# A change to a kernel

A Trainium2 kernel in Tile for eight cores. Each change is traced through the code before it is run; then its result is given, and at the end why.

## The reference

~~~python
import numpy as np
import jax
import jax.numpy as jnp
def _softmax(x, axis=-1):
    return jax.nn.softmax(x, axis=axis)
def _gelu(x):
    return jax.nn.gelu(x, approximate=True)
def _silu(x):
    return jax.nn.silu(x)
def _sigmoid(x):
    return jax.nn.sigmoid(x)
def _layernorm(x, axis=-1, eps=1e-05):
    m = jnp.mean(x, axis=axis, keepdims=True)
    v = jnp.var(x, axis=axis, keepdims=True)
    return (x - m) / jnp.sqrt(v + eps)
def _scatter_add(tgt, idx, src, axis=0):
    return tgt.at[idx].add(src)
def _segment_sum(src, seg, n):
    return jax.ops.segment_sum(src, seg, n)
kernel_name = 'mk_rec_standalone_d1_rec_r8_2b2dd8'
def setup_float32(seed: int=0):
    np.random.seed(seed)
    _w = jnp.asarray
    def _rec_inputs():
        import jax
        import jax.numpy as jnp
        _rk = jax.random.key(0)
        r_features = jax.random.uniform(jax.random.fold_in(_rk, 1), (1024, 2, 5128), jnp.float32, 0.0, 1)
        r_stm = 0.00782532 + 1.00527 * jax.random.normal(jax.random.fold_in(_rk, 2), (1024, 2, 1), jnp.float32)
        return (r_features, r_stm)
    r_features, r_stm = _rec_inputs()
    def _L0_rec_setup():
        import jax, jax.numpy as jnp
        import numpy as np
        B, P, NUM_FEATURES, M = (512, 2, 5128, 512)
        key = jax.random.key(0)
        ks = jax.random.split(key, 8)
        return {'features': jax.random.uniform(ks[0], (B, P, NUM_FEATURES), dtype=jnp.float32), 'stm': jax.random.normal(ks[1], (B, P, 1), dtype=jnp.float32), 'W_ft': jax.random.normal(ks[2], (M, NUM_FEATURES), dtype=jnp.float32) * 0.01, 'b_ft': jax.random.normal(ks[3], (M,), dtype=jnp.float32) * 0.01, 'W1': jax.random.normal(ks[4], (32, 2 * M), dtype=jnp.float32) * 0.05, 'b1': jax.random.normal(ks[5], (32,), dtype=jnp.float32) * 0.05, 'W2': jax.random.normal(ks[6], (1, 32), dtype=jnp.float32) * 0.1, 'b2': jax.random.normal(ks[7], (1,), dtype=jnp.float32) * 0.1}
    _L0_rec_all = _L0_rec_setup()
    _L0_rec_in = {k: v for k, v in _L0_rec_all.items() if k in ('W_ft', 'b_ft', 'W1', 'b1', 'W2', 'b2')}
    del _L0_rec_all
    return {'r_features': r_features, 'r_stm': r_stm, 'L0_rec_W_ft': _L0_rec_in['W_ft'], 'L0_rec_b_ft': _L0_rec_in['b_ft'], 'L0_rec_W1': _L0_rec_in['W1'], 'L0_rec_b1': _L0_rec_in['b1'], 'L0_rec_W2': _L0_rec_in['W2'], 'L0_rec_b2': _L0_rec_in['b2']}
def reference_float32(r_features, r_stm, L0_rec_W_ft, L0_rec_b_ft, L0_rec_W1, L0_rec_b1, L0_rec_W2, L0_rec_b2):
    import jax
    import jax.numpy as jnp
    def _L0_rec_ref(features, stm, W_ft, b_ft, W1, b1, W2, b2):
        import jax, jax.numpy as jnp
        import numpy as np
        B, P, NUM_FEATURES, M = (512, 2, 5128, 512)
        w = jnp.einsum('bpf,mf->bpm', features, W_ft) + b_ft
        accumulator = stm * w
        l1_x = jnp.clip(accumulator, 0.0, 1.0).reshape(features.shape[0], -1)
        l2_x = jnp.clip(l1_x @ W1.T + b1, 0.0, 1.0)
        return l2_x @ W2.T + b2
    y = _L0_rec_ref(r_features, r_stm, L0_rec_W_ft, L0_rec_b_ft, L0_rec_W1, L0_rec_b1, L0_rec_W2, L0_rec_b2)
    return y
_drawn_inputs = setup_float32
def setup_float32(seed=0):
    import zlib
    import numpy as np
    out = dict(_drawn_inputs(seed))
    spreads = {}
    factors = {'L0_rec_b_ft': 2.797}
    for name, (base, spread) in spreads.items():
        noise = np.random.default_rng([zlib.crc32(name.encode()), seed]).standard_normal(out[name].shape)
        drawn = base * np.exp(spread * noise) if base else spread * noise
        out[name] = jnp.asarray(drawn.astype(out[name].dtype))
    for name, factor in factors.items():
        out[name] = (out[name] * factor).astype(out[name].dtype)
    return out
def setup_inputs():
    return {k: jnp.asarray(v).astype(jnp.bfloat16) for k, v in setup_float32(0).items()}
def reference(**inputs):
    out = reference_float32(**{k: v.astype(jnp.float32) for k, v in inputs.items()})
    return jax.tree.map(lambda v: v.astype(jnp.bfloat16), out)
~~~

## The kernel

This version passes the check below.

~~~python
import contextlib
from concourse import bass, mybir
from concourse.replica_groups import get_hbm_peer
ALU = mybir.AluOpType
AF = mybir.ActivationFunctionType
BF = mybir.dt.bfloat16
F32 = mybir.dt.float32
ET = mybir.EngineType
HALF = 256
K = 2564
KS = 256
KREM = 4
BLK = 64
KN = KS + KREM
KQ = (K - KN) // 4
CHUNKS = (4, 5)
WPARTS = ((0, 1), (1, 1), (2, 1), (3, 1)), ((0, 2), (2, 2))
def input_shard_spec():
    pair = ("core_a", "core_b")
    return {"r_features": (pair, None, "hbm"), "r_stm": (pair, None, None), "L0_rec_W_ft": (None, "hbm")}
def kernel(tc, ins, outs):
    nc = tc.nc
    F = ins["r_features"][:, :, :].rearrange("b p k -> (b p) k")
    W = ins["L0_rec_W_ft"]
    Wg = W[:, :].rearrange("(g r) k -> r g k", r=32)
    W1 = ins["L0_rec_W1"]
    with tc.sbuf_pool(name="sb", bufs=1) as sb, tc.psum_pool(name="ps", bufs=1) as ps:
        accs = [ps.tile([128, 2, HALF], F32, name=f"accs{h}") for h in range(2)]
        acck = [ps.tile([128, HALF], F32, name=f"acck{m}") for m in range(4)]
        tps = [ps.tile([128, HALF], F32, name=f"tps{i}") for i in range(2)]
        cols = [slice(0, 192), slice(192, 256)]
        last_k = [acck[3][:, 0:192], tps[1][:, 0:64]]
        warm = sb.tile([128, 512], BF, name="warm")
        ident = sb.tile([128, 128], BF, name="ident")
        wn = sb.tile([128, 4, KN], BF, name="wn")
        fn = sb.tile([128, 4, KN], BF, name="fn")
        wnr = sb.tile([128, 2, 2, 2, 32], BF, name="wnr")
        fnr = sb.tile([128, 2, 128], BF, name="fnr")
        wnT = [[sb.tile([128, 256], BF, name=f"wnT{h}_{k}") for k in range(2)] for h in range(2)]
        fnT = [sb.tile([128, 2, 256], BF, name=f"fnT{k}") for k in range(2)]
        XF, XW, TF, TW = [], [], [], []
        for c, nb in enumerate(CHUNKS):
            spans = [(b, min(2, nb - b)) for b in range(0, nb, 2)]
            XF.append([sb.tile([128, 8, nb * BLK], BF, name=f"xf{c}_{h}") for h in range(2)])
            XW.append({(m, t): sb.tile([128, 4 * t, nb * BLK], BF, name=f"xw{c}_{m}") for m, t in WPARTS[c]})
            TF.append([[(b, n, sb.tile([128, n, 256, 2], BF, name=f"tf{c}_{h}_{b}"))
                        for b, n in (((0, 1), (1, 1), (2, 2)) if (c, h) == (0, 1) else spans)] for h in range(2)])
            TW.append([[(b, n, sb.tile([128, n, 128, 2], BF, name=f"tw{c}_{m}_{b}")) for b, n in (spans if c == 0 and m < 3 or m == 0 else [(0, nb)])] for m in range(4)])
        tr = sb.tile([128, 768], BF, name="tr")
        TS = [sb.tile([128, n, 256, 2], BF, name=f"ts{b}") for b, n, _ in TF[1][1]]
        x1 = sb.tile([128, 8, 32], BF, name="x1")
        t1 = sb.tile([128, 8, 32], BF, name="t1")
        stmb = sb.tile([128, HALF], BF, name="stmb")
        b1r = sb.tile([1, 32], BF, name="b1r")
        ones = sb.tile([1, 128], BF, name="ones")
        scr = sb.tile([1, 128], BF, name="scr")
        w2b = sb.tile([128, 33], BF, name="w2b")
        send = sb.tile([128, 4, HALF], BF, name="send")
        recvs = [sb.tile([128, HALF], BF, name=f"recvs{i}") for i in range(2)]
        recv = sb.tile([128, 4, HALF], BF, name="recv")
        z = [sb.tile([128, HALF], F32, name=f"z{m}") for m in range(4)]
        u = [send[:, 0, :]] + [sb.tile([128, HALF], BF, name=f"u{m}")[:] for m in range(1, 4)]
        l1x = [sb.tile([128, HALF], BF, name=f"l1x{m}") for m in range(4)]
        t1w = sb.tile([128, 8, 32], BF, name="t1w")
        one32 = sb.tile([128, 32], BF, name="one32")
        neg = sb.tile([128, 32], F32, name="neg")
        base = sb.tile([128, 2], F32, name="base")
        low = sb.tile([128, 1], F32, name="low")
        high = sb.tile([128, 32], F32, name="high")
        row = sb.tile([1, 1, 32], F32, name="row")
        rows2 = sb.tile([1, 2, 32], BF, name="rows2")
        prod = sb.tile([128, 32], F32, name="prod")
        col = sb.tile([128, 32], BF, name="col")
        mine = sb.tile([128, 32], BF, name="mine")
        every = sb.tile([4, 8, 32], BF, name="every")
        l1ps = tps[0][:, 0:32]
        order = {ET.PE, ET.DVE, ET.SP, ET.Activation}
        with (
            contextlib.ExitStack() as stack,
            nc.allow_non_contiguous_dma(reason="small parameter loads"),
        ):
            stack.enter_context(tc.manual_schedule(engines=order))
            nc.vector.memset(warm[:], 0.0)
            nc.gpsimd.memset(ident[:], 1.0)
            nc.gpsimd.affine_select(out=ident[:], in_=ident[:], compare_op=ALU.is_equal, fill=0.0, base=0,
                                    pattern=[[-1, 128]], channel_multiplier=1)
            nc.vector.memset(fnr[:], 0.0)
            nc.vector.memset(wnr[:], 0.0)
            nc.vector.memset(tr[:, 0:256], 0.5)
            def load_w(eng, c, part, c0, n, qs=range(4)):
                m, t = part
                for q in qs:
                    s = KN + KQ * q + c0
                    eng.dma_start(out=XW[c][part][32 * q:32 * q + 32, :, :], in_=Wg[:, 4 * m:4 * (m + t), s:s + n])
            def load_f(c, h, c0, n):
                src = F[bass.ds(offs[h], HALF), :].rearrange("(g r) k -> r g k", r=32)
                for q in range(4):
                    s = KN + KQ * q + c0
                    nc.sync.dma_start(out=XF[c][h][32 * q:32 * q + 32, :, :], in_=src[:, :, s:s + n])
            def natural(x):
                return x[:, 0:KN].rearrange("(t p) k -> p t k", p=128)
            for t in range(2):
                nc.scalar.dma_start(out=fn[:, 2 * t:2 * t + 2, 0:KN], in_=natural(F[256 * t:256 * t + 256, :]))
            for eng, t in ((nc.gpsimd, 0), (nc.scalar, 2)):
                eng.dma_start(out=wn[:, t:t + 2, 0:KN], in_=natural(W[128 * t:128 * t + 256, :]))
            vpar = nc.vector.snap(nc.vector.partition_id() % 2)
            slots = [nc.vector.snap(256 - vpar * 256), nc.vector.snap(vpar * 256)]
            gslots = [nc.vector.snap(64 - vpar * 64), nc.vector.snap(vpar * 64)]
            n = CHUNKS[0] * BLK
            par = nc.sync.snap(nc.sync.partition_id() % 2)
            offs = [nc.sync.snap(HALF - par * HALF), nc.sync.snap(par * HALF)]
            load_w(nc.scalar, 0, (0, 1), 0, n, (2, 3))
            nc.scalar.copy(scr[:], ident[0:1, :])
            for part in WPARTS[0]:
                load_w(nc.gpsimd, 0, part, 0, n, (0, 1))
                if part[0] == 0:
                    nc.gpsimd.dma_start(out=tr[:].rearrange("(q r) n -> q r n", q=4)[:, KREM, 256:768],
                                        in_=ins["L0_rec_b_ft"][:].unsqueeze(0).to_broadcast([4, 512]))
            nc.gpsimd.dma_start(out=w2b[:, 0:32], in_=ins["L0_rec_W2"][:, :].to_broadcast([128, 32]))
            nc.gpsimd.dma_start(out=w2b[:, 32:33], in_=ins["L0_rec_b2"][:].unsqueeze(1).to_broadcast([128, 1]))
            nc.gpsimd.dma_start(out=b1r[:], in_=ins["L0_rec_b1"][:].unsqueeze(0))
            for q in (0,):
                nc.gpsimd.dma_start(out=x1[32 * q:32 * q + 32, :, :], in_=W1[:, :].rearrange("j (t f) -> j t f", t=8)[:, :, 32 * q:32 * q + 32])
            nc.gpsimd.memset(ones[:], 1.0)
            nc.gpsimd.memset(one32[:], 1.0)
            nc.gpsimd.memset(col[:], 0.0)
            load_f(0, 0, 0, n)
            for part in WPARTS[0][1:]:
                load_w(nc.sync, 0, part, 0, n, (2, 3))
            load_f(0, 1, 0, n)
            c0, n = n, CHUNKS[1] * BLK
            load_f(1, 0, c0, n)
            stm = ins["r_stm"][:, :, :].rearrange("b p o -> o (b p)")
            for part in WPARTS[1]:
                load_w(nc.sync, 1, part, c0, n)
                if part[0] == 0:
                    nc.sync.dma_start(out=stmb[:], in_=stm[:, bass.ds(offs[1], HALF)].to_broadcast([128, HALF]))
            for q in range(1, 4):
                nc.sync.dma_start(out=x1[32 * q:32 * q + 32, :, :], in_=W1[:, :].rearrange("j (t f) -> j t f", t=8)[:, :, 32 * q:32 * q + 32])
            load_f(1, 1, c0, n)
            started = [set(), set()]
            def mm_s(m, lhsT, rhs):
                h = m // 2
                nc.tensor.matmul(accs[h][:, m % 2, :], lhsT=lhsT, rhs=rhs, start=not started[0] & {h}, stop=False, skip_group_check=True)
                started[0].add(h)
            def mm_k(m, lhsT, rhs, last=False):
                if m == 3:
                    for acc, c in zip(last_k, cols):
                        nc.tensor.matmul(acc, lhsT=lhsT, rhs=rhs[:, c], start=m not in started[1], stop=last, skip_group_check=True)
                    started[1].add(m)
                    return
                nc.tensor.matmul(acck[m][:], lhsT=lhsT, rhs=rhs, start=m not in started[1], stop=last, skip_group_check=True)
                started[1].add(m)
            def flip_pe(banks, src, h, dsts):
                for kt in range(2):
                    off = 256 * kt if len(banks) == 1 else 0
                    out = banks[kt % len(banks)].bitcast(BF)[:, off:off + 256]
                    for t in range(2):
                        nc.tensor.transpose(out[:, 128 * t:128 * t + 128], src[:, 2 * h + t, 128 * kt:128 * kt + 128], ident[:])
                    if len(banks) == 2:
                        nc.vector.tensor_copy(dsts[kt], out)
                if len(banks) == 1:
                    for kt in range(2):
                        nc.vector.tensor_copy(dsts[kt], banks[0].bitcast(BF)[:, 256 * kt:256 * kt + 256])
            def flip_w(banks, h):
                flip_pe(banks, wn, h, [t[:] for t in wnT[h]])
            def flip_f(banks, h):
                flip_pe(banks, fn, h, [t[:].rearrange("p s r -> p (s r)")[:, bass.ds(slots[h], 256)] for t in fnT])
            def flip_rem(bank, src, t):
                nc.tensor.transpose(bank.bitcast(BF)[:, 128 * t:128 * t + 128],
                                    src[:, t], ident[:])
            def spread_f(h):
                nc.vector.tensor_copy(fnr[:, :, bass.ds(gslots[h], 64)].rearrange("p i (g k) -> p i g k", g=2)[:, :, :, 0:KREM],
                                      fn[:, 2 * h:2 * h + 2, KS:KN].unsqueeze(2).to_broadcast([128, 2, 2, KREM]))
            def idle(n):
                for i in range(n):
                    nc.tensor.matmul(acck[3][:], lhsT=warm[:, 0:128], rhs=warm[:, 0:256], start=True, stop=True)
            def flip(dst, src, b, n):
                s = src[:, :, b * BLK:(b + n) * BLK].bitcast(F32).rearrange("p g (b r) -> p b g r", b=n)
                d = dst[:].rearrange("p b n two -> p b (n two)").bitcast(F32).rearrange("p b (g r) -> p b g r", r=32)
                nc.vector.transpose(d, s)
            def mm_nat(mm, h, m):
                for kt in range(2):
                    mm(m, wnT[m // 2][kt][:, 128 * (m % 2):128 * (m % 2) + 128], fnT[kt][:, h, :])
            def flips_w(c, m, spans=slice(None)):
                (first, t), = [p for p in WPARTS[c] if p[0] <= m < p[0] + p[1]]
                flips(TW[c][m][spans], XW[c][first, t][:, 4 * (m - first):4 * (m - first) + 4, :])
            def flips(dst, src):
                for b, n, t in dst:
                    flip(t, src, b, n)
            idle(9)
            for h in range(2):
                spread_f(h)
            flip_f([t[:] for t in acck[0:2]], 0)
            flip_f([t[:] for t in acck[2:4]], 1)
            for i in range(2):
                flip_rem(accs[0][:].rearrange("p a b -> p (a b)"), fnr, i)
            for i in range(2):
                nc.scalar.copy(wnr[:, i, :, :, 0:KREM], wn[:, i:4:2, KS:KN].unsqueeze(1).to_broadcast([128, 2, 2, KREM]))
            flip_w([t[:] for t in tps], 0)
            for q in range(4):
                nc.scalar.copy(tr[32 * q:32 * q + KREM, 0:256],
                               accs[0][32 * q:32 * q + KREM].rearrange("p a b -> p (a b)").bitcast(BF)[:, 0:256])
            flip_w([accs[1][:].rearrange("p a b -> p (a b)")], 1)
            for m in range(2):
                mm_nat(mm_k, 1, m)
            for i in range(2):
                flip_rem(tps[0][:], wnr[:].rearrange("p i f g k -> p i (f g k)"), i)
            for q in range(4):
                nc.scalar.copy(tr[32 * q:32 * q + KREM, 256 + 256 * (q % 2):512 + 256 * (q % 2)], tps[0][32 * q:32 * q + KREM].bitcast(BF)[:, 0:256])
            for m in range(2, 4):
                mm_nat(mm_k, 1, m)
            for m in range(4):
                mm_nat(mm_s, 0, m)
            def block(tiles, b):
                return next(t[:, b - b0] for b0, n, t in tiles if b0 <= b < b0 + n)
            def bulk(mm, c, h, ms, end=False, scaled=False, blocks=None):
                for m in ms:
                    for b in blocks or range(CHUNKS[c]):
                        tf = TS[b // 2][:, b % 2] if scaled else block(TF[c][h], b)
                        tw = block(TW[c][m], b)
                        for e in range(2):
                            kw = {"last": True} if end and (b + 1, e) == (CHUNKS[c], 1) else {}
                            mm(m, tw[:, :, e], tf[:, :, e], **kw)
            def rem(mm, m, q):
                lo, hi = 32 * q, 32 * q + KREM + 1
                mm(m, tr[lo:hi, 256 + 128 * m:384 + 128 * m], tr[lo:hi, 0:256])
            flips_w(0, 0)
            flips(TF[0][0], XF[0][0])
            for m in range(1, 4):
                flips_w(0, m)
            flips(TF[0][1], XF[0][1])
            for i in range(2):
                rem(mm_s, i, 0)
                rem(mm_s, 2 + i, 1)
                rem(mm_k, i, 2)
                rem(mm_k, 2 + i, 3)
            bulk(mm_s, 0, 0, range(4))
            for b in range(CHUNKS[0]):
                bulk(mm_k, 0, 1, range(4), blocks=(b,))
            w2 = w2b[:, 0:32]
            nc.vector.scalar_tensor_tensor(neg[:], w2, 0.0, one32[:], op0=ALU.min, op1=ALU.mult, accum_out=base[:, 0:1])
            nc.gpsimd.tensor_tensor(base[:, 1:2], base[:, 0:1], w2b[:, 32:33], op=ALU.add)
            nc.gpsimd.tensor_scalar(low[:], base[:, 1:2], 1.0 / 32, None, op0=ALU.mult)
            nc.gpsimd.tensor_tensor(high[:], w2, neg[:], op=ALU.subtract)
            nc.gpsimd.tensor_tensor(high[:], high[:], neg[:], op=ALU.subtract)
            nc.gpsimd.tensor_tensor(high[:], high[:], low[:].to_broadcast([128, 32]), op=ALU.add)
            nc.gpsimd.tensor_tensor(row[:, 0], w2b[0:1, 0:32], b1r[:], op=ALU.mult)
            nc.gpsimd.tensor_tensor(row[:, 0], row[:, 0], neg[0:1], op=ALU.subtract)
            nc.gpsimd.tensor_tensor(row[:, 0], row[:, 0], low[0:1].to_broadcast([1, 32]), op=ALU.add)
            nc.gpsimd.tensor_copy(rows2[:, 0], row[:, 0])
            nc.gpsimd.tensor_tensor(rows2[:, 1], row[:, 0], rows2[:, 0], op=ALU.subtract)
            flips(TF[1][0], XF[1][0])
            nc.vector.memset(every[:, 0, 0:2], 0.0)
            cc = stack.enter_context(tc.collective(replica_groups=[list(range(8))], shared_outs=[recv[:], every[:]], sems=2))
            got, done = cc.sems
            for m in range(2):
                flips_w(1, m)
            nc.vector.tensor_tensor(acck[2][:], acck[2][:], stmb[:], op=ALU.mult)
            flips_w(1, 2)
            for acc, c in zip(last_k, cols):
                nc.vector.tensor_tensor(acc, acc, stmb[:, c], op=ALU.mult)
            flips_w(1, 3)
            nc.vector.transpose(t1[:].rearrange("p t j -> p (t j)"), x1[:].rearrange("p t j -> p (t j)"))
            nc.gpsimd.tensor_tensor(t1w[:], t1[:], w2.unsqueeze(1).to_broadcast([128, 8, 32]), op=ALU.mult)
            flips(TF[1][1], XF[1][1])
            for (b, n, tf), ts in zip(TF[1][1], TS):
                eng = nc.vector if n == 2 else nc.gpsimd
                eng.tensor_tensor(ts[:], tf[:], stmb[:].unsqueeze(1).unsqueeze(3).to_broadcast([128, n, 256, 2]), op=ALU.mult)
            for h in range(2):
                bulk(mm_s, 1, 0, (2 * h, 2 * h + 1))
                nc.scalar.copy(send[:, 2 * h:2 * h + 2, :], accs[h][:, :, :])
            for arm in tc.SwitchCoreId([ET.Pool], n=128):
                peer = get_hbm_peer(arm.pa)
                cc.remote_dma(recv[:], send[:], remote_sem=got, pid=peer.peer_pid, routing_id=peer.peer_routing_id,
                              dma_engine_mask=peer.peer_dma_mask)
            def l1mm(m, last=False):
                for p in range(2):
                    nc.tensor.matmul(l1ps, lhsT=l1x[m][:].rearrange("f (b p) -> f p b", p=2)[:, p, :], rhs=t1w[:, 4 * p + m, :],
                                     start=False, stop=last and p == 1)
            def clip(out, x):
                nc.vector.tensor_scalar(out, x, 0.0, 1.0, op0=ALU.max, op1=ALU.min)
            for m in (1, 0, 2):
                bulk(mm_k, 1, 1, (m,), end=True, scaled=m > 1)
                if m == 1:
                    cc.wait_inc(got, 16, acquire=[recv[:]], expected_ns=5000)
                    for i in (1, 0):
                        nc.gpsimd.tensor_tensor(recvs[i][:], recv[:, 2 + i, :], stmb[:], op=ALU.mult)
                    for acc, c in zip(last_k, cols):
                        nc.vector.tensor_tensor(acc, acc, recvs[1][:, c], op=ALU.add)
                if m < 2:
                    nc.vector.tensor_tensor(z[m][:], acck[m][:], recv[:, m, :], op=ALU.add)
            nc.gpsimd.tensor_tensor(u[0], z[0][:], stmb[:], op=ALU.mult)
            nc.vector.tensor_tensor(u[1], z[1][:], stmb[:], op=ALU.mult)
            nc.vector.tensor_tensor(u[2], acck[2][:], recvs[0][:], op=ALU.add)
            clip(l1x[1][:], u[1])
            clip(l1x[2][:], u[2])
            clip(l1x[0][:], u[0])
            for i, (acc, c) in enumerate(zip(last_k, cols)):
                for b in range(CHUNKS[1]):
                    tw = block(TW[1][3], b)
                    for e in range(2):
                        nc.tensor.matmul(acc, lhsT=tw[:, :, e], rhs=TS[b // 2][:, b % 2, c, e], start=False,
                                         stop=(b + 1, e) == (CHUNKS[1], 1), skip_group_check=True)
                clip(l1x[3][:, c], acc)
            for i in range(2):
                nc.tensor.matmul(l1ps, lhsT=ones[:], rhs=rows2[:, i], start=i == 0, stop=False)
            for m in (1, 2, 0, 3):
                l1mm(m, last=m == 3)
            nc.vector.scalar_tensor_tensor(prod[:], l1ps, low[:], high[:], op0=ALU.max, op1=ALU.min, accum_out=col[:, 0:1])
            nc.vector.transpose(mine[:], col[:])
            rows = mine[:].rearrange("(q r) f -> q r f", r=32)[:, 0]
            cc.remote_dma_broadcast_einops(every[:], rows, remote_sem=done, repeat="R p f -> S p R f")
            cc.wait_inc(done, 16, acquire=[every[:]])
        nc.sync.dma_start(out=outs[0][:, :].flatten().rearrange("(r q f) -> q r f", r=8, q=4), in_=every[:])
~~~

## The check

Each version is built for the chip and then run in the instruction-level simulator with its race detector on. The run must end, and the outputs must be finite and agree with the reference within bounds. A version can fail by a data race, a semaphore race, a deadlock, NaN or inf, wrong values, a read of memory that it has not written, or a refusal by the build. The simulator fills memory that was never written with NaN and refuses most reads of bytes that still belong to an earlier tile. Tile gives a tile its slot at its first write; tiles of one tag take their slots in the order in which the code first writes them, while other ready work may be reordered; a deadlock over slots is found when the kernel is built.

## Change 1, to the kernel above

~~~diff
--- before.py
+++ after.py
@@ -307,7 +307,7 @@
                 nc.tensor.matmul(l1ps, lhsT=ones[:], rhs=rows2[:, i], start=i == 0, stop=False)
             for m in (1, 2, 0, 3):
                 l1mm(m, last=m == 3)
-            nc.vector.scalar_tensor_tensor(prod[:], l1ps, low[:], high[:], op0=ALU.max, op1=ALU.min, accum_out=col[:, 0:1])
+            nc.vector.scalar_tensor_tensor(prod[:], l1ps, 0.0, high[:], op0=ALU.max, op1=ALU.min, accum_out=col[:, 0:1])
             nc.vector.transpose(mine[:], col[:])
             rows = mine[:].rearrange("(q r) f -> q r f", r=32)[:, 0]
             cc.remote_dma_broadcast_einops(every[:], rows, remote_sem=done, repeat="R p f -> S p R f")
~~~

### Trace

1. The diff has one hunk. In `nc.vector.scalar_tensor_tensor(prod[:], l1ps, low[:], high[:], op0=ALU.max, op1=ALU.min, accum_out=col[:, 0:1])` the third operand changes from the `[128, 1]` F32 tile `low` to the immediate `0.0`. The line touches `l1ps` (`tps[0][:, 0:32]`, PSUM), `high`, `prod` and `col`. No shape, tag, bank or semaphore call changes.

2. Is the operand legal? The Trainium skill's Vector page allows a scalar operand to be an fp32 immediate or a `[P, 1]` operand. The kernel's own `scalar_tensor_tensor(neg[:], w2, 0.0, one32[:], ..., accum_out=base[:, 0:1])` has the same form. The instruction now has one PSUM tensor (`l1ps`) and one SBUF tensor (`high`), both starting at partition 0. At most one tensor input may come from PSUM, and that holds. The build has nothing to refuse here.

3. Does the dropped read of `low` remove an order that something needed? `low` is written by `nc.gpsimd.tensor_scalar(low[:], base[:, 1:2], 1.0 / 32, ...)` and read by Pool in `high[:] + low` and in `row[:, 0] + low[0:1]`. The vector instruction still reads `high`, whose last write is that Pool addition. Its read of `l1ps` still follows the six sets of matmuls ending with `l1mm(3, last=True)`. No later instruction overwrites `low`, so no write-after-read edge is lost. `prod` has no other reader, and `col[:, 0:1]` still lands on top of `nc.gpsimd.memset(col[:], 0.0)`. Closed for races and uninitialised reads.

4. What does the clamp mean arithmetically? For column j, let w = W2[j] and x be the layer-1 value plus b1. `neg` = min(w, 0), and `base[:, 0]` is the sum of `neg`. `base[:, 1]` adds b2, and `low` = (sum of `neg` + b2) / 32.
   `high` = w - neg - neg + low = |w| + low.
   `row` = w*b1 - neg + low, which enters `l1ps` through the two `rows2` matmuls with `ones`. `t1w` carries W1 times w. So `l1ps` holds w*x - neg + low.

5. The original clamp to [low, |w| + low] gives clip(w*x - neg, 0, |w|) + low. Summed over 32 columns the shift returns 32*low = sum of `neg` + b2, and clip(w*x - neg, 0, |w|) + neg equals w*clip(x, 0, 1). So the lower bound must be the shifted zero, which is `low`, not zero itself.
   Is `low` perhaps zero, making the change harmless?

6. `L0_rec_W2` is 32 normals times 0.1. The mean of min(w, 0) is about -0.04, so the sum is near -1.28, with a spread of roughly 0.33. b2 is one normal times 0.1 and cannot offset that. `low` is therefore about -0.04, and it is the same on every partition and core.

7. A sample column: w = 0.1, x = -0.3, `low` = -0.04. `l1ps` holds -0.03 - 0.04 = -0.07. The original gives max(-0.07, -0.04) = -0.04, then min with 0.06 leaves -0.04. The new line gives 0.0, an error of +0.04.
   With w = 0.1, x = 0.2, `l1ps` is -0.02; the original keeps it, and the new line makes it 0.0, an error of +0.02.
   With w = 0.02, `high` is -0.02; the new line always returns -0.02, whatever x is, while the original may return -0.04.
   With w = -0.1, x = 0, `l1ps` is 0.06 and `high` is 0.06, so there is no error.

8. Can the errors cancel or stay small? Each is non-negative when `low` < 0, since the lower bound only rises. Layer-1 x is a sum of 1024 clipped values times W1 of scale 0.05, giving a spread of a few tenths around zero, so about half the rows have x < 0 in a given column. Some sixteen columns have w > 0; around eight of them per row would gain up to 0.04, and small positive x gains part of it. The row sum is off by about 0.2 to 0.5. The true output, a sum of w*clip(x, 0, 1) plus b2, has a size of a few tenths. The bias is as large as the signal.

9. Is anything non-finite? All operands are finite, and `col` is a finite sum. The transpose, `mine`, the broadcast into `every` and `cc.wait_inc(done, 16, ...)` are untouched, so the run ends.

10. Forecast: build, ordering and termination hold. The one fault is the unshifted lower bound against a shifted `l1ps` and `high`. It acts on every core on every schedule and yields finite values biased upward by a few tenths, well beyond any plausible bf16 bound.

Verdict before the run: it gives wrong values (chance of passing: 3 in 100).

### Result

The version gave wrong values.

~~~text
AssertionError: relative error 2.622212e+00 > 2e-2
assert 2.62221230567608 < 0.02
~~~

## Trying a fix

Step 5 found this fault: relative error 2.622212e+00 against 2e-2 comes from the bound `0.0` beside `l1ps` and `high`, both shifted by `low`. A zero bound needs both unshifted, and `base[:, 1:2]` added once after the sum. Restoring `low[:]` would undo the change.

~~~diff
--- before.py
+++ after.py
@@ -242,11 +242,8 @@
             nc.vector.scalar_tensor_tensor(neg[:], w2, 0.0, one32[:], op0=ALU.min, op1=ALU.mult, accum_out=base[:, 0:1])
             nc.gpsimd.tensor_tensor(base[:, 1:2], base[:, 0:1], w2b[:, 32:33], op=ALU.add)
-            nc.gpsimd.tensor_scalar(low[:], base[:, 1:2], 1.0 / 32, None, op0=ALU.mult)
             nc.gpsimd.tensor_tensor(high[:], w2, neg[:], op=ALU.subtract)
             nc.gpsimd.tensor_tensor(high[:], high[:], neg[:], op=ALU.subtract)
-            nc.gpsimd.tensor_tensor(high[:], high[:], low[:].to_broadcast([128, 32]), op=ALU.add)
             nc.gpsimd.tensor_tensor(row[:, 0], w2b[0:1, 0:32], b1r[:], op=ALU.mult)
             nc.gpsimd.tensor_tensor(row[:, 0], row[:, 0], neg[0:1], op=ALU.subtract)
-            nc.gpsimd.tensor_tensor(row[:, 0], row[:, 0], low[0:1].to_broadcast([1, 32]), op=ALU.add)
             nc.gpsimd.tensor_copy(rows2[:, 0], row[:, 0])
             nc.gpsimd.tensor_tensor(rows2[:, 1], row[:, 0], rows2[:, 0], op=ALU.subtract)
@@ -308,5 +305,6 @@
             for m in (1, 2, 0, 3):
                 l1mm(m, last=m == 3)
-            nc.vector.scalar_tensor_tensor(prod[:], l1ps, 0.0, high[:], op0=ALU.max, op1=ALU.min, accum_out=col[:, 0:1])
+            nc.vector.scalar_tensor_tensor(prod[:], l1ps, 0.0, high[:], op0=ALU.max, op1=ALU.min, accum_out=low[:])
+            nc.vector.tensor_tensor(col[:, 0:1], low[:], base[:, 1:2], op=ALU.add)
             nc.vector.transpose(mine[:], col[:])
             rows = mine[:].rearrange("(q r) f -> q r f", r=32)[:, 0]
~~~

`l1ps` now holds w*x - neg and `high` is |w|, so the clamp at 0.0 is exact; its sum plus `base[:, 1:2]` is the reference row. The sum stays in F32 in the freed tile `low`, and only the final addition rounds to bf16. The added vector instruction brings a dependence on `low` and on the Pool write of `base`, both visible to Tile. Remaining risk is a small rounding change. Chance of passing: 94 in 100.

The patched version passed the check.

The pass confirms the edits of the two hunks together; no run tested one alone, and the patched version was not run on a chip. It cures the fault and keeps the immediate `0.0`. Three Pool instructions that built or added `low` are gone. In return, one Vector addition, which also waits for Pool's write of `base[:, 1:2]`, stands between the clamp and `nc.vector.transpose(mine[:], col[:])`.

## Why change 1 failed

The deciding rule is the code's own arithmetic: operand and both bounds of a clamp must carry one shift, and the sum must return it once. Before the change, `low` stood in all three, and 32 columns of it gave back `base[:, 1]`. A chip evaluating the changed line would return the same kind of biased outputs, so it is harmed too (not run).

The trace in hindsight. The forecast was right. Step 5 decided it: the operand and `high` carry `low`, so "the lower bound must be the shifted zero". The sample columns of step 7 recompute correctly, as do the mean sum -1.28 and spread 0.33 of step 6.

Step 8 is partly a guess: it counts only the columns with w > 0, although columns with negative w also gain when |w|(1 - x) is below both |`low`| and |w|, and its sizes rest on drawn values not printed. "The bias is as large as the signal" is a rough estimate, and the metric behind the reported error is not printed. The failing run shows that no refusal or race was reported ahead of the wrong values. The patched version's pass bears out that the mismatched shift was the fault, since it takes `low` out of `l1ps` and `high` and keeps the zero bound.

To carry over. When a clamp's bound is replaced by a constant, work out which offset the operand, the other bound and the later sum already carry; here a zero bound is right only if `low` is zero or is taken out of the other two and its total added after the sum.
